# A change to a kernel

A Trainium2 kernel in raw Bass. Each change is traced through the code before it is run; then its result is given, and at the end why.

## The inputs

From the reference program:

~~~python
kernel_name = 'mk_xattn_seq_d2_seqx_r8_bd6df9'
~~~

The reference program's inputs, by name, type and shape:

~~~text
x: float32 [4, 256, 256]
ctx_2048: float32 [4, 512, 256]
L0_xattn_w_q: float32 [256, 256]
L0_xattn_w_k: float32 [256, 256]
L0_xattn_w_v: float32 [256, 256]
L0_xattn_w_o: float32 [256, 256]
L0_xattn_alpha: float32 []
L1_xattn_ln1_scale: float32 [256]
L1_xattn_ln1_offset: float32 [256]
L1_xattn_wq1: float32 [256, 2048]
L1_xattn_bq1: float32 [2048]
L1_xattn_wk1: float32 [256, 2048]
L1_xattn_bk1: float32 [2048]
L1_xattn_wv1: float32 [256, 2048]
L1_xattn_bv1: float32 [2048]
L1_xattn_wo1: float32 [2048, 256]
L1_xattn_bo1: float32 [256]
L1_xattn_bias_k1: float32 [1, 1, 16, 128]
L1_xattn_bias_v1: float32 [1, 1, 16, 128]
L1_xattn_ln2_scale: float32 [256]
L1_xattn_ln2_offset: float32 [256]
L1_xattn_wq2: float32 [256, 2048]
L1_xattn_bq2: float32 [2048]
L1_xattn_wk2: float32 [256, 2048]
L1_xattn_bk2: float32 [2048]
L1_xattn_wv2: float32 [256, 2048]
L1_xattn_bv2: float32 [2048]
L1_xattn_wo2: float32 [2048, 256]
L1_xattn_bo2: float32 [256]
L1_xattn_bias_k2: float32 [1, 1, 16, 128]
L1_xattn_bias_v2: float32 [1, 1, 16, 128]
L1_xattn_ln_mlp_scale: float32 [256]
L1_xattn_ln_mlp_offset: float32 [256]
L1_xattn_w_fc1: float32 [256, 1024]
L1_xattn_b_fc1: float32 [1024]
L1_xattn_w_fc2: float32 [1024, 256]
L1_xattn_b_fc2: float32 [256]
~~~

## The kernel

This version passes the check below. Parts that the changes do not touch are left out, as marked.

~~~python
from contextlib import ExitStack
import concourse.bass as bass
from concourse import mybir
F32 = mybir.dt.float32
F32R = mybir.dt.float32r
ALU = mybir.AluOpType
ACT = mybir.ActivationFunctionType
AX_X = mybir.AxisListType.X
P = 128
B, LQ, D = 4, 256, 256
T = 512
HEADS, DH = 16, 128
F = 1024
QT = LQ // P
DC = D // P
TC = T // P
FC = F // P
PAIRS = HEADS // 2
# ... lines 19 to 22 left out
SCALE = float(DH) ** -0.5
WK, WQ, WV, WO = range(4)
HI, LO = 0, 1
PASSES = ((HI, LO), (LO, HI), (HI, HI))
BQ, BK, BV, BIAS_K, BIAS_V, LN_G, LN_O, FC1_B = 0, 16, 32, 48, 64, 80, 82, 84
# ... lines 28 to 40 stand in the diff
    FILL = {name: n for n, name in enumerate(fill_order)}
    NF0 = len(fill_order)
    MLP_FILL = NF0 + 2 * 5 * B * PAIRS - 5
    MLP_ORDER = [1, 0, 2, 3]
    def unit(l, r, k):
# ... lines 46 to 54 stand in the diff
    LAST_AT = [LOOP_AT[l] + PER_PAIR[l] * (PAIRS - 1) for l in range(2)]
    def use0(what):
        return USES0.index(what)
    def use_last(l, what):
        return LAST_AT[l] + LAST[l].index(what)
    def use_out(l, r, b):
        if isinstance(r, int) and r == PAIRS - 1:
            return use_last(l, f"out{b}")
        return r * PER_PAIR[l] + (LOOP_AT[l] + (b + 1 if l == 0 and b else b))
    def use_ra(r):
        return use_last(0, "ra") if isinstance(r, int) else r * PER_PAIR[0] + (LOOP_AT[0] + 1)
    USES = LAST_AT[1] + len(LAST[1])
    with ExitStack() as ctx:
        def sb(name, shape, dt=F32):
            return ctx.enter_context(nc.sbuf_tensor(name, shape, dt))
        def ps(name, shape):
            return ctx.enter_context(nc.psum_tensor(name, shape, F32))
        def sem(name):
            return ctx.enter_context(nc.semaphore(name))
# ... lines 74 to 77 left out
        out_ps = ps("out_ps", [P, 512])
        down_ps = [[out_ps[:, 0:D], scores[:, 0, 0:D]], [mix_ps[:, 0:D], scores[:, 1, 0:D]]]
        cT = sb("cT", [P, 2, DC, B * T], F32R)
        hT = sb("hT", [P, 2, DC, B * LQ], F32R)
# ... lines 82 to 96 left out
        wbS = sb("wbS", [P, 2, 2, DC, HEADS], F32R)
# ... lines 98 to 111 left out
        h_full = sb("h_full", [P, DC, LQ])
# ... lines 113 to 115 left out
        ident = sb("ident", [P, P])
        ones = sb("ones", [P, P])
        b2_row = sb("b2_row", [P, D])
        bo_row = sb("bo_row", [P, 2, D])
# ... lines 120 to 125 stand in the diff
        r_full = sb("r_full", [P, D])
        wb_two = sb("wb_two", [P, DC, 2])
        p_pair = sb("p_pair", [P, B * QT, 2])
        act_bias = sb("act_bias", [P, 2, 2])
        nsb = sb("nsb", [P, B * QT, HEADS])
# ... lines 131 to 140 left out
        minus_half = sb("minus_half", [P, QT])
        rstd = sb("rstd", [P, QT])
        d_w0 = [sem(f"d_w0_{i}") for i in range(4)]
        d_nat = [sem(f"d_nat{i}") for i in range(2)]
        d_x = sem("d_x")
        d_vec = sem("d_vec")
        d_small = sem("d_small")
        d_mlp = [sem(f"d_mlp_fc{i}") for i in (1, 2)]
        d_wq, d_wo, d_bk = sem("d_ck_wq"), sem("d_ck_wo"), sem("d_ck_bk")
        d_w = [sem(f"d_w_{n}") for n in "kqvo"]
        d_out = sem("d_out")
        fill_done, fill_hi, fill_lo = sem("fill_done"), sem("fill_hi"), sem("fill_lo")
        scores_done, max_ready, shift_ready, exp_done = sem("scores_done"), sem("max_ready"), sem("shift_ready"), sem("exp_done")
        act_bias_ready, eb_ready, zsum_ready, rz_ready, norm_done = sem("act_bias_ready"), sem("eb_ready"), sem("zsum_ready"), sem("rz_ready"), sem("norm_done")
        pt_done, pt_hi, pt_lo = sem("pt_done"), sem("pt_hi"), sem("pt_lo")
        mix_done, mix_hi, mix_lo = sem("mix_done"), sem("mix_hi"), sem("mix_lo")
        out_done, out_free = sem("out_done"), sem("out_free")
        w_ready = [sem(f"w_ready_{n}") for n in "kqvo"]
        split_hi = [sem(f"split_hi_{n}") for n in "kqvo"]
        w0_hi, w0_ready = sem("w0_hi"), sem("w0_ready")
        nat_hi, nat_ready = sem("nat_hi"), sem("nat_ready")
        consts_ready = sem("consts_ready")
        pool_chain, chain = sem("pool_chain"), sem("dve_chain")
        var_ready, rstd_ready, xn_ready, hT_ready = (sem(n) for n in ("var_ready", "rstd_ready", "xn_ready", "hT_ready"))
        nsb_ready, pb_ready, pbT_hi, pbT_ready = sem("nsb_ready"), sem("pb_ready"), sem("pbT_hi"), sem("pbT_ready")
        vec_ready, rt_ready, wb_used, wb_ready = sem("vec_ready"), sem("rt_ready"), sem("wb_used"), sem("wb_ready")
        wb_products, wb_pairs, r_ready = sem("wb_products"), sem("wb_pairs"), sem("r_ready")
        mlp_hi, mlp_ready = sem("mlp_hi"), sem("mlp_ready")
        down_done, result_ready = sem("down_done"), sem("result_ready")
# ... lines 170 to 180 left out
        def _(sp):
            ctx_dram = A["ctx_2048"].rearrange("b (c p) d -> b p c d", p=P)
            def load_w0(w):
                sp.dma_start(w_raw[:, w], w0_dram[w].rearrange("(c p) n -> p c n", p=P)).then_inc(d_w0[w], 16)
            def load_pair(l, w, r):
                sp.dma_start(w_raw[:, w], pair_dram(l, w, r)).then_inc(d_w[w], 16)
            sp.dma_start(nat_raw[:, 0], ctx_dram[0]).then_inc(d_nat[0], 16)
            load_w0(WQ)
            load_w0(WK)
            sp.dma_start(x[:], A["x"].rearrange("b (t p) d -> p (b t) d", p=P)).then_inc(d_x, 16)
            sp.dma_start(nat_raw[:, 1], ctx_dram[1]).then_inc(d_nat[1], 16)
            load_w0(WV)
            load_w0(WO)
            sp.dma_start(alpha[:], A["L0_xattn_alpha"].partition_broadcast(P)).then_inc(d_small, 16)
            sp.wait_ge(consts_ready, 5)
            rows = [("bq", BQ), ("bk", BK), ("bv", BV), ("bias_k", BIAS_K), ("bias_v", BIAS_V)]
            for l in range(2):
                for name, at in rows:
                    v = stage_dram(l, name)
                    if len(v.shape) == 4:
# ... lines 201 to 203 left out
                    sp.dma_start(vec_raw[at:at + HEADS, l, :], v).then_inc(d_vec, 16)
                for v, at in ((A[f"L1_xattn_ln{l+1}_scale"], LN_G), (A[f"L1_xattn_ln{l+1}_offset"], LN_O)):
                    sp.dma_start(vec_raw[at:at + DC, l, :], v.rearrange("(c k) -> c k", k=P)).then_inc(d_vec, 16)
            for v, at, n in ((A["L1_xattn_b_fc1"], FC1_B, FC), (A["L1_xattn_ln_mlp_scale"], FC1_B + FC, DC),
                             (A["L1_xattn_ln_mlp_offset"], FC1_B + FC + DC, DC)):
                sp.dma_start(vec_raw[at:at + n, 0, :], v.rearrange("(c k) -> c k", k=P)).then_inc(d_vec, 16)
            def ctx_batch(b):
                sp.wait_ge(fill_done, FILL[f"cT{b-2}1"] + 1)
                sp.wait_ge(nat_ready, b - 1)
                sp.dma_start(nat_raw[:, b % 2], ctx_dram[b]).then_inc(d_nat[b % 2], 16)
            ctx_batch(2)
            sp.wait_ge(w0_ready, 3)
# ... lines 216 to 220 left out
            def heads_of_wq(l, first, n):
                cols = bass.ds(first * DH, n * DH)
                sp.dma_start(ck_wq[:, :, 0:n * DH], wq_cols[l][:, :, cols]).then_inc(d_wq, 16)
                sp.dma_start(ck_bk[:, 0:n * DH], bk_cols[l][cols].partition_broadcast(P)).then_inc(d_bk, 16)
            def heads_of_wo(l, first, n):
                sp.dma_start(ck_wo[:, 0:n, :], wo_rows[l][:, bass.ds(first, n), :]).then_inc(d_wo, 16)
            heads_of_wq(0, 0, CHUNK_H)
            heads_of_wo(0, 0, CHUNK_H)
            sp.wait_ge(fill_done, FILL["WoT"] + 1)
            load_pair(0, WO, 0)
            ctx_batch(3)
            sp.dma_start(b2_row[:], A["L1_xattn_b_fc2"].partition_broadcast(P)).then_inc(d_small, 16)
            for l in range(2):
                sp.dma_start(bo_row[0:1, l, :], stage_dram(l, "bo").rearrange("(a n) -> a n", a=1)).then_inc(d_small, 16)
            for n in range(1, CHUNKS):
                sp.wait_ge(wb_used, n)
                heads_of_wq(0, n * CHUNK_H, CHUNK_H)
                sp.wait_ge(fill_done, FILL[f"RA{n-1}"] + 1)
                heads_of_wo(0, n * CHUNK_H, CHUNK_H)
            sp.wait_ge(wb_used, CHUNKS)
            heads_of_wq(1, 0, 2)
            sp.wait_ge(fill_done, FILL[f"RA{CHUNKS-1}"] + 1)
            heads_of_wo(1, 0, 2)
            def next_pair(l, r, ln, rn):
                for w in (WK, WQ, WV, WO):
                    sp.wait_ge(w_ready[w], r + (PAIRS * l + 1))
                    load_pair(ln, w, rn)
            with sp.Fori(0, PAIRS - 1) as r:
                next_pair(0, r, 0, r + 1)
                sp.wait_ge(wb_used, r + (CHUNKS + 1))
                heads_of_wq(1, r * 2 + 2, 2)
                sp.wait_ge(out_done, use_ra(r) + 1)
                heads_of_wo(1, r * 2 + 2, 2)
            next_pair(0, PAIRS - 1, 1, 0)
            sp.dma_start(w1_raw, A["L1_xattn_w_fc1"].rearrange("(c p) f -> p c f", p=P)).then_inc(d_mlp[0], 16)
            with sp.Fori(0, PAIRS - 1) as r:
                next_pair(1, r, 1, r + 1)
            for w in range(4):
                sp.wait_ge(w_ready[w], 2 * PAIRS)
            sp.dma_start(w2_raw, A["L1_xattn_w_fc2"].rearrange("(c p) n -> p c n", p=P)).then_inc(d_mlp[1], 16)
            out_dram = A["out"].rearrange("b (t p) d -> b p t d", p=P)
            for n, b in enumerate(MLP_ORDER):
                sp.wait_ge(result_ready, n + 1)
                sp.dma_start(out_dram[b], x[:, QT * b:QT * (b + 1), :]).then_inc(d_out, 16)
            sp.wait_ge(d_out, 16 * B)
        @block.gpsimd
        def _(pool):
# ... lines 268 to 277 left out
            nc.gpsimd.memset(ones[:], 1.0).then_inc(consts_ready, 1)
# ... lines 279 to 281 left out
            def split(hi, lo, raw, hi_sem, hi_count, done_sem):
                one = (ones[:, 0:1] if len(raw.shape) == 2 else ones[:, 0:1].rearrange("p (a b) -> p a b", a=1)).broadcast_to(raw.shape)
                nc.gpsimd.tensor_tensor(hi, raw, one, ALU.mult).then_inc(hi_sem, 1)
# ... lines 285 to 354 left out
        def _(act):
# ... lines 356 to 364 left out
            def pair_bias(l, r):
                both = vecT[:, l, 0:2 * HEADS].rearrange("p (w h) -> p w h", w=2)
                nc.scalar.activation(act_bias[:], both[:, :, bass.ds(r * 2, 2)], ACT.Copy).then_inc(act_bias_ready, 1)
            def startup_fill(name):
                f = FILL[name]
                pj = proj[f % 2]
                halves = pj[:].rearrange("p (a n) -> p a n", a=2)
                b = int(name[2]) if name[0] in "xc" else 0
                if name == "vec":
                    ins = hi_copy(f, vecT[:], pj[:, 0:2 * P].rearrange("p (a n) -> p a n", a=2))
                elif name == "M":
                    ins = hi_copy(f, mS[:, HI], halves)
                elif name[:2] == "xT":
                    ins = hi_copy(f, hT[:, HI, :, b * LQ:(b + 1) * LQ], halves)
                elif name[:2] == "cT":
                    ins = hi_copy(f, cT[:, HI, int(name[3]), b * T:(b + 1) * T], pj[:])
                elif name == "WoT":
                    ins = hi_copy(f, w0S[:, HI, WO], halves)
                elif name == "N":
                    ins = hi_copy(f, nS[:, HI], halves)
                elif name[0] == "G":
                    ins = hi_copy(f, gS[:, HI], halves)
                elif name[:2] == "RA":
# ... lines 388 to 393 stand in the diff
                    return step_fill_hi(f, {"K0": 0, "Q": 1, "K1": 2, "Va": 3, "Vb": 4}[name], 0, 0, 0, f % 2)
                ins.then_inc(fill_hi, 1)
            def step_fill_hi(f, kind, l, r, b, bank):
                pj = proj[bank]
                if kind in (0, 2):
                    h = kind // 2
                    ins = hi_biased(f, l, r, [(kT[:, HI, h], pj[:], (1, h))])
                elif kind == 1:
                    ins = hi_biased(f, l, r, [(qT[:, HI, h], pj[:, h * LQ:(h + 1) * LQ], (0, h)) for h in range(2)])
                else:
                    c = 2 * (kind - 3)
                    ins = hi_copy(f, vS[:, HI, b % 2, c:c + 2], pj[:].rearrange("p (c n) -> p c n", c=2))
                ins.then_inc(fill_hi, 1)
            def probsT_hi(u):
                for j in range(2):
                    act.wait_ge(pt_done, u * 2 + (j + 1))
                    nc.scalar.activation(probsT[:, HI, 2 * j:2 * j + 2], probsT_ps[:, 2 * j:2 * j + 2], ACT.Copy).then_inc(pt_hi, 1)
            def mix_hi_copy(u, dst, src):
                act.wait_ge(mix_done, u + 1)
                nc.scalar.activation(dst, src, ACT.Copy).then_inc(mix_hi, 1)
            def exps0(b):
                act.wait_ge(shift_ready, b + 1)
                for t in range(QT):
                    nc.scalar.activation(probs[:, t], scores[:, t], ACT.Exp, bias=shift[:, t:t + 1], scale=SCALE0,
                                         accum_out=z[:, t:t + 1]).then_inc(exp_done, 1)
# ... lines 419 to 431 left out
            def ln_full(n, use, l):
                act.wait_ge(out_done, use + 1)
                if n:
                    act.wait_ge(hT_ready, n)
# ... lines 436 to 440 left out
                ins.then_inc(out_free, 1)
            def mlp_gelu(n):
                f = n % FC
                act.wait_ge(fill_done, MLP_FILL + n + 1)
                if n >= 2:
                    act.wait_ge(fill_lo, MLP_FILL + n - 1)
                nc.scalar.activation(gelu_full[:, n % 2], proj[(MLP_FILL + n) % 2][:], ACT.Gelu,
                                     bias=vecT[:, 0, FC1_B + f:FC1_B + f + 1]).then_inc(fill_hi, 1)
            def ctx_hi(b):
                act.wait_ge(d_nat[b % 2], 16 * (b // 2 + 1))
                if b >= 2:
                    act.wait_ge(mix_done, b - 1)
                nc.scalar.activation(nat[:, b % 2, HI], nat_raw[:, b % 2], ACT.Copy).then_inc(nat_hi, 1)
            def w0_copy(w):
                act.wait_ge(d_w0[w], 16)
                nc.scalar.activation(w0S[:, HI, w], w_raw[:, w], ACT.Copy).then_inc(w0_hi, 1)
# ... lines 457 to 476 stand in the diff
                        pair_bias(0, 0)
# ... lines 478 to 484 stand in the diff
            startup_fill("RB0")
            def body(l, r, nxt):
                last = isinstance(r, int)
                for k in range(UNITS):
# ... lines 489 to 497 left out
                    def mix_out():
                        mix_hi_copy(u, mixT[:, HI, h], mix_ps[:, 0:LQ])
                        if last and h == 1:
                            act.wait_ge(out_done, use_last(l, f"pbT{b}") + 1)
                            nc.scalar.activation(pbT[:, HI], out_ps[:, 0:LQ], ACT.Copy).then_inc(pbT_hi, 1)
# ... lines 503 to 534 left out
        def _(dve):
# ... lines 536 to 548 left out
            def startup_fill(name):
                f = FILL[name]
                pj = proj[f % 2]
                halves = pj[:].rearrange("p (a n) -> p a n", a=2)
                b = int(name[2]) if name[0] in "xc" else 0
                if name == "vec":
                    dve.wait_ge(fill_hi, f + 1)
                    for l in range(2):
                        v = vecT[:, l]
                        nc.vector.tensor_copy(vt2[:, l, :, 0], v[:, BV:BV + HEADS])
                        nc.vector.tensor_tensor(vt2[:, l, :, 1], v[:, BIAS_V:BIAS_V + HEADS], v[:, BV:BV + HEADS], ALU.subtract)
                        ins = nc.vector.tensor_tensor(bqk[:, l], v[:, BQ:BQ + HEADS], v[:, BIAS_K:BIAS_K + HEADS], ALU.mult)
                elif name == "M":
                    ins = lo_sub(f, mS[:, LO], halves, mS[:, HI])
                elif name[:2] == "xT":
                    ins = lo_sub(f, hT[:, LO, :, b * LQ:(b + 1) * LQ], halves, hT[:, HI, :, b * LQ:(b + 1) * LQ])
                elif name[:2] == "cT":
                    c = int(name[3])
                    ins = lo_sub(f, cT[:, LO, c, b * T:(b + 1) * T], pj[:], cT[:, HI, c, b * T:(b + 1) * T])
                elif name == "WoT":
                    ins = lo_sub(f, w0S[:, LO, WO], halves, w0S[:, HI, WO])
                elif name == "N":
                    ins = lo_sub(f, nS[:, LO], halves, nS[:, HI])
                elif name[0] == "G":
                    ins = lo_sub(f, gS[:, LO], halves, gS[:, HI])
                elif name[:2] == "RA":
                    c = int(name[2])
                    dve.wait_ge(fill_hi, f + 1)
                    half = pj[:, 0:DC * CHUNK_H * 2].rearrange("p (c h v) -> p c h v", c=DC, v=2)[:, :, :, 1]
                    ins = nc.vector.tensor_copy(rt_raw[:, 0, 1, :, c * CHUNK_H:(c + 1) * CHUNK_H], half)
                elif name[:2] == "RB":
                    dve.wait_ge(fill_hi, f + 1)
                    ins = r_split(0)
                else:
                    return step_fill_lo(f, {"K0": 0, "Q": 1, "K1": 2, "Va": 3, "Vb": 4}[name], 0, 0, 0, f % 2)
                ins.then_inc(fill_lo, 1)
            def wb_chunk(c):
                dve.wait_ge(d_wq, 16 * (c + 1))
                dve.wait_ge(d_bk, 16 * (c + 1))
                for i in range(DC):
                    ins = nc.vector.tensor_tensor(ck_wq[:, i], ck_wq[:, i], ck_bk[:], ALU.mult)
                link(ins)
                nc.vector.reduce_sum(wb_full[:, 0, :, c * CHUNK_H:(c + 1) * CHUNK_H],
                                     ck_wq[:].rearrange("p c (h k) -> p c h k", k=DH), AX_X).then_inc(wb_used, 1)
                if c == CHUNKS - 1:
                    dve.wait_ge(wb_used, c + 1)
                    split(wbS[:, HI, 0], wbS[:, LO, 0], wb_full[:, 0]).then_inc(wb_ready, 1)
            def wb_pair(r):
                dve.wait_ge(d_wq, r * 16 + 16 * (CHUNKS + 1))
                dve.wait_ge(d_bk, r * 16 + 16 * (CHUNKS + 1))
                for i in range(DC):
                    ins = nc.vector.tensor_tensor(ck_wq[:, i, 0:PW], ck_wq[:, i, 0:PW], ck_bk[:, 0:PW], ALU.mult)
# ... lines 601 to 603 left out
                dve.wait_ge(wb_used, r + (CHUNKS + 1))
                nc.vector.tensor_tensor(wb_full[:, 1, :, bass.ds(r * 2, 2)], wb_two[:], wb_two[:], ALU.max).then_inc(wb_pairs, 1)
            def ra_pair(r):
                dve.wait_ge(out_done, use_ra(r) + 1)
                src = out_ps[:, 0:DC * 4].rearrange("p (c h v) -> p c h v", c=DC, v=2)
                for v in range(2):
                    ins = nc.vector.tensor_scalar(rt_raw[:, 1, v, :, bass.ds(r * 2, 2)], src[:, :, :, v], 1.0, None, ALU.mult)
                ins.then_inc(out_free, 1)
            def r_columns(l):
                dve.wait_ge(consts_ready, 5)
                nc.vector.reduce_sum(rt[:, :, 0:1], rt_raw[:, l, 0], AX_X)
                nc.vector.tensor_copy(rt[:, :, 1:1 + HEADS], rt_raw[:, l, 1]).then_inc(rt_ready, 1)
            def r_split(l):
                dve.wait_ge(d_small, 64)
                link(nc.vector.tensor_tensor(r_full[0:1, :], r_full[0:1, :], bo_row[0:1, l, :], ALU.add))
                return split(rS[:, HI, l], rS[:, LO, l], r_full[:])
            def step_fill_lo(f, kind, l, r, b, bank):
                pj = proj[bank]
                if kind in (0, 2):
                    h = kind // 2
                    ins = lo_sub(f, kT[:, LO, h], pj[:], kT[:, HI, h], vecT[:, l, bass.ds(r * 2 + (BK + h), 1)])
                elif kind == 1:
                    for h in range(2):
                        ins = lo_sub(f, qT[:, LO, h], pj[:, h * LQ:(h + 1) * LQ], qT[:, HI, h], vecT[:, l, bass.ds(r * 2 + (BQ + h), 1)])
                else:
                    c = 2 * (kind - 3)
                    ins = lo_sub(f, vS[:, LO, b % 2, c:c + 2], pj[:].rearrange("p (c n) -> p c n", c=2), vS[:, HI, b % 2, c:c + 2])
                ins.then_inc(fill_lo, 1)
# ... lines 632 to 643 left out
            def shift0(b):
                maxima(b)
                nc.vector.tensor_scalar(shift[:], mx[:], -SCALE0, None, ALU.mult).then_inc(shift_ready, 1)
            def shifts(l, r, k):
                b, h = k // 2, k % 2
                maxima(unit(l, r, k))
                nc.vector.scalar_tensor_tensor(shift[:].rearrange("p (t a) -> p t a", a=1),
                                               mx[:].rearrange("p (t a) -> p t a", a=1), -SCALE,
                                               nsb[:, QT * b:QT * (b + 1), bass.ds(r * 2 + h, 1)],
                                               ALU.mult, ALU.min).then_inc(shift_ready, 1)
            def sums(l, r, k):
                u = unit(l, r, k)
                dve.wait_ge(eb_ready, u - B + 1)
                for t in range(QT):
                    if t:
                        dve.wait_ge(exp_done, u * 2 + 2)
                    nc.vector.tensor_tensor(zsum[:, t:t + 1], z[:, t:t + 1], eb[:, t:t + 1], ALU.add).then_inc(zsum_ready, 1)
# ... lines 661 to 666 left out
            def add_out(use, b):
                dve.wait_ge(out_done, use + 1)
                xb = x[:, QT * b:QT * (b + 1)]
                nc.vector.tensor_tensor(xb, out_ps[:].rearrange("p (t n) -> p t n", t=QT), xb, ALU.add).then_inc(out_free, 1)
            def ln_stats(use, b):
                dve.wait_ge(out_free, use + 1)
# ... lines 673 to 678 left out
                nc.vector.tensor_scalar(var[:], mv[:, :, 1], EPS, None, ALU.add).then_inc(var_ready, 1)
            def ln_x(n, b, mlp=False):
                dve.wait_ge(rstd_ready, n + 1)
                for t in range(QT):
                    ins = nc.vector.tensor_scalar(xn[:, t], x[:, QT * b + t], mv[:, t, 0:1], rstd[:, t:t + 1], ALU.subtract, ALU.mult)
                ins.then_inc(xn_ready, 1)
                if mlp:
                    for t in range(QT):
                        nc.vector.tensor_tensor(x[:, QT * b + t], x[:, QT * b + t], b2_row[:], ALU.add)
            def ln_split(use, b):
# ... lines 689 to 699 stand in the diff
            def w0_sub(n, w):
                dve.wait_ge(w0_hi, n + 1)
                nc.vector.tensor_tensor(w0S[:, LO, w], w_raw[:, w], w0S[:, HI, w].bitcast(F32), ALU.subtract).then_inc(w0_ready, 1)
            def sums0(b):
                dve.wait_ge(exp_done, 2 * b + 2)
                link(nc.vector.reciprocal(rz0[:, b], z[:]))
                link(nc.vector.tensor_scalar(rz0[:, b], rz0[:, b], alpha[:], None, ALU.mult))
            w0_sub(0, WQ)
            w0_sub(1, WK)
            for name in first_fills:
                startup_fill(name)
            shift0(0)
            for name in second_fills:
                startup_fill(name)
            w0_sub(2, WV)
            dve.wait_ge(d_small, 16)
            sums0(0)
            for b in range(B):
# ... lines 718 to 729 stand in the diff
                use = use0(f"delta{b}")
                dve.wait_ge(out_done, use + 1)
                for t in range(QT):
                    xt = x[:, QT * b + t]
# ... lines 734 to 752 stand in the diff
                    b, h = k // 2, k % 2
                    u = unit(l, r, k)
                    to = (l, r, b + 1) if b < B - 1 else (nxt + (0,) if nxt else None)
                    after = (l, r, k + 1) if k < UNITS - 1 else (nxt + (0,) if nxt else None)
                    if h == 0 and b:
                        add_out(use_out(l, r, b - 1), b - 1)
                        if last:
                            ln_stats(use_last(l, f"out{b - 1}"), b - 1)
# ... lines 761 to 770 left out
                    if h == 0:
                        fill(0)
                        sums(*after)
                        if l == 0 and k == 2:
                            wb_pair(r)
                            ra_pair(r)
# ... lines 777 to 788 stand in the diff
                            if b:
                                ln_split(use_last(l, f"lnT{b - 1}"), b - 1)
                            pair_weights(l, r, b, b + 1)
# ... lines 792 to 794 left out
                        mix_lo_sub(u, mixT[:, LO, h], mix_ps[:, 0:LQ], mixT[:, HI, h])
                        if last:
                            dve.wait_ge(pbT_hi, B * l + b + 1)
                            nc.vector.tensor_tensor(pbT[:, LO], out_ps[:, 0:LQ], pbT[:, HI].bitcast(F32), ALU.subtract).then_inc(out_free, 1)
# ... lines 799 to 802 left out
            for l in range(2):
                with dve.Fori(0, PAIRS - 1) as r:
                    body(l, r, (l, r + 1))
                body(l, PAIRS - 1, (1, 0) if l == 0 else None)
# ... lines 807 to 819 stand in the diff
                mlp_split(n)
            def result(n):
                b = MLP_ORDER[n]
                dve.wait_ge(down_done, n + 1)
                for t in range(QT):
                    xt = x[:, QT * b + t]
                    ins = nc.vector.tensor_tensor(xt, down_ps[b % 2][t], xt, ALU.add)
                ins.then_inc(result_ready, 1)
            ln_split(use_last(1, f"lnT{B - 1}"), B - 1)
# ... lines 829 to 836 left out
        def _(pe):
            def product(out, pairs):
                n = len(pairs) * len(PASSES)
                i = 0
                for a, b_ in pairs:
                    for s, t in PASSES:
                        ins = nc.tensor.matmul(out, a(s), b_(t), start=(i == 0), stop=(i == n - 1))
                        i += 1
                return ins
            def fill_bank(f):
                if isinstance(f, int) and f < 2:
                    return
                pe.wait_ge(fill_lo, f - 1)
            def startup_fill(name):
                f = FILL[name]
                pj = proj[f % 2]
# ... lines 853 to 873 left out
                elif name == "WoT":
                    pe.wait_ge(d_w0[WO], 16)
                    for v in range(DC):
                        for o in range(DC):
                            ins = nc.tensor.transpose(pj[:, (v * DC + o) * P:(v * DC + o + 1) * P], w_raw[:, WO, o, v * P:(v + 1) * P], ident[:])
                elif name == "N":
                    pe.wait_ge(w0_ready, 3)
                    pe.wait_ge(fill_lo, FILL["WoT"] + 1)
                    for i in range(DC):
                        ins = product(pj[:, i * D:(i + 1) * D],
                                      [(lambda s, v=v: w0S[:, s, WV, v, i * P:(i + 1) * P], lambda s, v=v: w0S[:, s, WO, v]) for v in range(DC)])
                elif name[0] == "G":
                    b = int(name[1])
                    pe.wait_ge(fill_lo, max(FILL["M"], FILL[f"xT{b}"]) + 1)
                    for j in range(DC):
                        ins = product(pj[:, j * LQ:(j + 1) * LQ],
                                      [(lambda s, i=i: mS[:, s, i, j * P:(j + 1) * P], lambda s, i=i: hT[:, s, i, b * LQ:(b + 1) * LQ]) for i in range(DC)])
                elif name[:2] == "RA":
                    ck, l = int(name[2]), 0
                    pe.wait_ge(d_wo, 16 * (ck + 1))
                    for c in range(DC):
# ... lines 895 to 905 stand in the diff
                pj = proj[bank]
                if wait:
                    fill_bank(f)
# ... lines 909 to 912 left out
                if kind in (0, 2):
                    h = kind // 2
                    ins = product(pj[:], [(lambda s, c=c: wS[:, s, WK, c, h * DH:(h + 1) * DH], lambda s, c=c: cT[:, s, c, b * T:(b + 1) * T]) for c in range(DC)])
                elif kind == 1:
                    for h in range(2):
                        ins = product(pj[:, h * LQ:(h + 1) * LQ],
                                      [(lambda s, c=c: wS[:, s, WQ, c, h * DH:(h + 1) * DH], lambda s, c=c: hT[:, s, c, b * LQ:(b + 1) * LQ]) for c in range(DC)])
# ... lines 920 to 925 left out
            def unit_scores(l, r, k, ready):
                h = k % 2
                u = unit(l, r, k)
                pe.wait_ge(fill_lo, ready + 1)
# ... lines 930 to 941 left out
            def mix(l, r, k, ready):
# ... lines 943 to 945 left out
                if ready is not None:
                    pe.wait_ge(fill_lo, ready + 1)
# ... lines 948 to 956 left out
            def step_out(l, r, b):
                last = isinstance(r, int)
# ... lines 959 to 961 left out
                use = use_out(l, r, b)
                pe.wait_ge(out_free, use)
                for t in range(QT):
                    terms = [(lambda s, h=h: mixT[:, s, h, t * P:(t + 1) * P], lambda s, h=h: wS[:, s, WO, h]) for h in range(2)]
                    if last:
                        if l:
                            pe.wait_ge(r_ready, 1)
                        terms.append((lambda s: pbT[:, s, t * P:(t + 1) * P], lambda s: rS[:, s, l]))
                    ins = product(out_ps[:, t * D:(t + 1) * D], terms)
                ins.then_inc(out_done, 1)
            def ln_transposes(n, use):
                pe.wait_ge(xn_ready, n + 1)
                pe.wait_ge(out_free, use)
                for c in range(DC):
                    for t in range(QT):
                        ins = nc.tensor.transpose(out_ps[:, (c * QT + t) * P:(c * QT + t + 1) * P], xn[:, t, c * P:(c + 1) * P], ident[:])
                ins.then_inc(out_done, 1)
            def bias_logits(n, use, l, b):
# ... lines 980 to 996 stand in the diff
                    ins = product(scores[:, t], [(lambda s, j=j: gS[:, s, j, t * P:(t + 1) * P], lambda s, j=j: cT[:, s, j, b * T:(b + 1) * T])
                                                 for j in range(DC)])
                ins.then_inc(scores_done, 1)
            pe.wait_ge(consts_ready, 5)
            for name in first_fills:
                startup_fill(name)
            scores0(0)
            for name in second_fills:
                startup_fill(name)
            for b in range(B):
# ... lines 1007 to 1010 left out
                for name in slot_fills[b]:
# ... lines 1012 to 1016 left out
                for i in range(DC):
                    ins = product(mix_ps[:, i * LQ:(i + 1) * LQ],
                                  [(lambda s, c=c: nat[:, b % 2, s, c, i * P:(i + 1) * P], lambda s, c=c: probsT[:, s, c]) for c in range(TC)])
                ins.then_inc(mix_done, 1)
                if b:
                    ln_transposes(b - 1, use0(f"lnT{b-1}"))
                pe.wait_ge(mix_lo, b + 1)
                pe.wait_ge(fill_lo, FILL["N"] + 1)
                if b:
                    pe.wait_ge(out_free, use0(f"delta{b}"))
                for t in range(QT):
# ... lines 1028 to 1043 stand in the diff
                for c in range(DC):
                    for h in range(2):
                        at = (c * 2 + h) * 2
                        v = vt2[:, 1, bass.ds(r * 2 + h, 1), :].rearrange("p a v -> p (a v)")
                        ins = nc.tensor.matmul(out_ps[:, at:at + 2], ck_wo[:, h, c * P:(c + 1) * P], v, start=True, stop=True)
                ins.then_inc(out_done, 1)
            def up(n):
# ... lines 1051 to 1057 left out
                if f == 0:
                    pe.wait_ge(hT_ready, 8 + 2 * half + 2)
# ... lines 1060 to 1068 left out
            def body(l, r, nxt):
                last = isinstance(r, int)
                for k in range(UNITS):
# ... lines 1072 to 1086 left out
                    if h == 0:
                        fill(0)
                        if l == 0 and k == 2:
# ... lines 1090 to 1097 stand in the diff
                    else:
                        fill(3)
                        mix(l, r, k, None)
                        if last:
                            pe.wait_ge(out_free, use_last(l, f"pbT{b}"))
                            pe.wait_ge(pb_ready, (PAIRS - 1 + B) * l + PAIRS + b)
                            for t in range(QT):
                                ins = nc.tensor.transpose(out_ps[:, t * P:(t + 1) * P], p_bias[:, QT * b + t], ident[:])
                            ins.then_inc(out_done, 1)
                        fill(4)
                        step_out(l, r, b)
            for l in range(2):
                with pe.Fori(0, PAIRS - 1) as r:
                    body(l, r, (l, r + 1))
                body(l, PAIRS - 1, (1, 0) if l == 0 else None)
                n = 4 * (l + 1) + B - 1
                if l == 1:
# ... lines 1115 to 1129 stand in the diff
                if i == 0:
                    pe.wait_ge(out_free, USES)
                for f in range(FC):
                    if i == 1:
                        pe.wait_ge(fill_lo, MLP_FILL + f + 1)
# ... lines 1135 to 1137 left out
            for f in range(FC + 2):
                if f < FC:
                    up(FC + f)
                if f >= 2:
                    pe.wait_ge(fill_lo, MLP_FILL + FC + f - 1)
# ... lines 1143 to 1170 left out
~~~

## The check

Each version is built for the chip and then run in the instruction-level simulator with its race detector on. The run must end, and the outputs must be finite and agree with the reference within bounds. A version can fail by a data race, a semaphore race, a deadlock, NaN or inf, wrong values, a read of memory that it has not written, or a refusal by the build. The simulator fills memory that was never written with NaN and refuses most reads of bytes that still belong to an earlier tile.

## Change 1, to the kernel above

~~~diff
--- before.py
+++ after.py
@@ -28,13 +28,13 @@
 CHUNK_H = 4
 CHUNKS = HEADS // CHUNK_H
 def startup_fills():
-    first = ["xT0", "cT00", "cT01", "M", "G0"]
-    second = ["xT1", "cT10", "cT11", "G1"]
-    slots = []
-    for b in range(B):
-        ahead = [f"xT{b+2}", f"cT{b+2}0", f"cT{b+2}1", f"G{b+2}"] if b < B - 2 else []
-        slots.append((["vec", "WoT", "N"] if b == 0 else []) + ahead + [[], ["K0", "K1"], ["Va", "Vb", "RA0"], ["RA1", "RA2"]][b])
-    tail = ["Q", "RA3", "RB0"]
+    first = ["xT0", "cT00", "M", "cT01", "xT1", "G0", "cT10"]
+    second = ["G1", "cT11", "WoT"]
+    slots = [["xT2", "cT20", "cT21", "N", "G2", "vec"],
+             ["xT3", "cT30", "cT31", "G3", "K0", "K1", "RA0"],
+             ["Va", "Vb", "RA1", "Q"],
+             ["RA2"]]
+    tail = ["RA3", "RB0"]
     return first, second, slots, tail, first + second + sum(slots, []) + tail
 def xattn_kernel(nc, A):
     first_fills, second_fills, slot_fills, tail_fills, fill_order = startup_fills()
@@ -46,9 +46,10 @@
         return r * UNITS + (B + UNITS * PAIRS * l + k)
     def step_fill(l, r, b, f):
         return r * (5 * B) + (NF0 + 5 * B * PAIRS * l + 5 * b + f - 5)
-    USES0 = ["delta0", "lnT0", "delta1", "lnT1", "delta2", "lnT2", "delta3", "sb0", "sb1", "sb2", "lnT3", "sb3"]
-    LAST = [["pbT0", "out0", "ra", "lnT0", "pbT1", "out1", "sb0", "lnT1", "pbT2", "out2", "sb1", "lnT2",
-             "pbT3", "out3", "sb2", "lnT3", "sb3", "rb"],
+    USES0 = ["delta0", "lnT0", "delta1", "lnT1", "delta2", "lnT2", "delta3",
+             "sbT0", "sb0", "sbT1", "sb1", "lnT3", "sbT2", "sb2", "sbT3", "sb3"]
+    LAST = [["pbT0", "out0", "ra", "lnT0", "pbT1", "out1", "sbT0", "sb0", "lnT1",
+             "pbT2", "out2", "sbT1", "sb1", "lnT2", "pbT3", "out3", "sbT2", "rb", "sb2", "lnT3", "sbT3", "sb3"],
             ["pbT0", "out0", "lnT0", "pbT1", "out1", "lnT1", "pbT2", "out2", "lnT2", "pbT3", "out3", "lnT3"]]
     PER_PAIR = [B + 1, B]
     LOOP_AT = [len(USES0), len(USES0) + PER_PAIR[0] * (PAIRS - 1) + len(LAST[0])]
@@ -120,6 +121,8 @@
         alpha = sb("alpha", [P, 1])
         vt2 = sb("vt2", [P, 2, HEADS, 2])
         bqk = sb("bqk", [P, 2, HEADS])
+        bqk_sum = sb("bqk_sum", [HEADS, 2])
+        logits = sb("logits", [HEADS, LQ])
         wb_full = sb("wb_full", [P, 2, DC, HEADS])
         rt_raw = sb("rt_raw", [P, 2, 2, DC, HEADS])
         rt = sb("rt", [P, DC, P])
@@ -388,6 +391,8 @@
                     c = int(name[2])
                     half = pj[:, 0:DC * CHUNK_H * 2].rearrange("p (c h v) -> p c h v", c=DC, v=2)[:, :, :, 0]
                     ins = hi_copy(f, rt_raw[:, 0, 0, :, c * CHUNK_H:(c + 1) * CHUNK_H], half)
+                    if c == 0:
+                        ins = nc.scalar.activation(bqk_sum[:], pj[0:HEADS, 32:34], ACT.Copy)
                 elif name[:2] == "RB":
                     ins = hi_copy(f, r_full[:], pj[:, 0:D])
                 else:
@@ -457,20 +462,18 @@
             ctx_hi(0)
             w0_copy(WQ)
             w0_copy(WK)
-            for name in first_fills:
+            for name in first_fills + second_fills[:1]:
                 startup_fill(name)
-            for name in second_fills:
+            exps0(0)
+            for name in second_fills[1:]:
                 startup_fill(name)
             w0_copy(WV)
-            exps0(0)
             ctx_hi(1)
             for b in range(B):
                 probsT_hi(b)
-                if b < B - 1:
-                    exps0(b + 1)
-                if b in (1, 2):
-                    ctx_hi(b + 1)
-                for name in slot_fills[b]:
+                for n, name in enumerate(slot_fills[b]):
+                    if n == 2 and b < B - 1:
+                        exps0(b + 1)
                     startup_fill(name)
                     if name == "vec":
                         act.wait_ge(fill_hi, FILL["vec"] + 1)
@@ -478,7 +481,8 @@
                 mix_hi_copy(b, mixT[:, HI], mix_ps[:].rearrange("p (c q) -> p c q", c=DC))
                 if b:
                     ln_full(b - 1, use0(f"lnT{b-1}"), 0)
-            startup_fill("Q")
+                if b in (1, 2):
+                    ctx_hi(b + 1)
             exps(0, 0, 0)
             startup_fill("RA3")
             ln_full(B - 1, use0(f"lnT{B-1}"), 0)
@@ -689,11 +693,12 @@
                 dve.wait_ge(out_free, use + 1)
                 hi, lo = (hT[:, s, :, b * LQ:(b + 1) * LQ] for s in (HI, LO))
                 split(hi, lo, h_full[:]).then_inc(hT_ready, 1)
-            def bias_logits(use, b):
+            def bias_logits(use, l):
                 dve.wait_ge(out_done, use + 1)
-                nc.vector.tensor_scalar(nsb[:, QT * b:QT * (b + 1)],
-                                        out_ps[:, 0:QT * HEADS].rearrange("p (t h) -> p t h", t=QT),
-                                        -SCALE, None, ALU.mult).then_inc(out_free, 1)
+                nc.vector.tensor_scalar(logits[:], out_ps[0:HEADS, 0:LQ], bqk_sum[:, l:l + 1], -SCALE, ALU.add, ALU.mult).then_inc(out_free, 1)
+            def logits_rows(use, b):
+                dve.wait_ge(out_done, use + 1)
+                nc.vector.tensor_copy(nsb[:, QT * b:QT * (b + 1)], out_ps[:, 0:QT * HEADS].rearrange("p (t h) -> p t h", t=QT)).then_inc(out_free, 1)
             def mlp_split(n):
                 dve.wait_ge(fill_hi, MLP_FILL + n + 1)
                 split(gelu[HI][n % FC], gelu[LO][n % FC], gelu_full[:, n % 2]).then_inc(fill_lo, 1)
@@ -718,12 +723,16 @@
                 if b < B - 1:
                     shift0(b + 1)
                 probsT_lo(b)
-                if b < B - 1:
-                    sums0(b + 1)
-                for name in slot_fills[b]:
+                if b:
+                    ln_x(b - 1, b - 1)
+                if b == B - 1:
+                    wb_chunk(CHUNKS - 2)
+                for n, name in enumerate(slot_fills[b]):
+                    if n == 2 and b < B - 1:
+                        sums0(b + 1)
                     startup_fill(name)
                 if b:
-                    wb_chunk(b - 1)
+                    wb_chunk(b - 1 if b < B - 1 else CHUNKS - 1)
                 mix_lo_sub(b, mixT[:, LO], mix_ps[:].rearrange("p (c q) -> p c q", c=DC), mixT[:, HI])
                 if b:
                     ln_split(use0(f"lnT{b-1}"), b - 1)
@@ -734,19 +743,21 @@
                     ins = nc.vector.scalar_tensor_tensor(xt, out_ps[:, t * D:(t + 1) * D], rz0[:, b, t:t + 1], xt, ALU.mult, ALU.add)
                 ins.then_inc(out_free, 1)
                 ln_stats(use, b)
-                ln_x(b, b)
-            startup_fill("Q")
-            wb_chunk(CHUNKS - 1)
-            bias_logits(use0("sb0"), 0)
+            bias_logits(use0("sbT0"), 0)
+            logits_rows(use0("sb0"), 0)
+            ln_x(B - 1, B - 1)
             shifts(0, 0, 0)
+            bias_logits(use0("sbT1"), 0)
+            startup_fill("RA3")
+            r_columns(0)
+            logits_rows(use0("sb1"), 1)
             sums(0, 0, 0)
-            startup_fill("RA3")
-            bias_logits(use0("sb1"), 1)
-            bias_logits(use0("sb2"), 2)
             ln_split(use0(f"lnT{B-1}"), B - 1)
-            r_columns(0)
+            bias_logits(use0("sbT2"), 0)
             startup_fill("RB0")
-            bias_logits(use0("sb3"), 3)
+            logits_rows(use0("sb2"), 2)
+            bias_logits(use0("sbT3"), 0)
+            logits_rows(use0("sb3"), 3)
             def body(l, r, nxt):
                 last = isinstance(r, int)
                 for k in range(UNITS):
@@ -777,12 +788,16 @@
                             if last:
                                 dve.wait_ge(wb_pairs, PAIRS)
                                 split(wbS[:, HI, 1], wbS[:, LO, 1], wb_full[:, 1]).then_inc(wb_ready, 1)
+                                dve.wait_ge(out_free, use_ra(r) + 1)
+                                r_columns(1)
                         if last and b:
                             ln_x(4 * (l + 1) + b - 1, b - 1, mlp=l == 1)
                         fill(1)
                         if last and l == 0 and b >= 2:
-                            bias_logits(use_last(l, f"sb{b - 2}"), b - 2)
+                            bias_logits(use_last(l, f"sbT{b - 2}"), 1)
                         mix_lo_sub(u, mixT[:, LO, h], mix_ps[:, 0:LQ], mixT[:, HI, h])
+                        if last and l == 0 and b >= 2:
+                            logits_rows(use_last(l, f"sb{b - 2}"), b - 2)
                         fill(2)
                     else:
                         if last:
@@ -807,13 +822,14 @@
                 ln_stats(use_last(l, f"out{B - 1}"), B - 1)
                 ln_x(4 * (l + 1) + B - 1, B - 1, mlp=l == 1)
                 if l == 0:
-                    bias_logits(use_last(l, f"sb{B - 2}"), B - 2)
-                    ln_split(use_last(l, f"lnT{B - 1}"), B - 1)
-                    bias_logits(use_last(l, f"sb{B - 1}"), B - 1)
-                    r_columns(1)
+                    bias_logits(use_last(l, f"sbT{B - 2}"), 1)
                     use = use_last(0, "rb")
                     dve.wait_ge(out_done, use + 1)
                     nc.vector.tensor_copy(r_full[:], out_ps[:, 0:D]).then_inc(out_free, 1)
+                    logits_rows(use_last(l, f"sb{B - 2}"), B - 2)
+                    ln_split(use_last(l, f"lnT{B - 1}"), B - 1)
+                    bias_logits(use_last(l, f"sbT{B - 1}"), 1)
+                    logits_rows(use_last(l, f"sb{B - 1}"), B - 1)
                     dve.wait_ge(out_free, use + 1)
                     r_split(1).then_inc(r_ready, 1)
             for n in range(5, FC):
@@ -895,11 +911,16 @@
                         for h in range(CHUNK_H):
                             at = (c * CHUNK_H + h) * 2
                             ins = nc.tensor.matmul(pj[:, at:at + 2], ck_wo[:, h, c * P:(c + 1) * P], vt2[:, l, ck * CHUNK_H + h, :], start=True, stop=True)
+                    if ck == 0:
+                        for l in range(2):
+                            ins = nc.tensor.matmul(pj[0:HEADS, 32 + l:33 + l], bqk[:, l], ones[:, 0:1], start=True, stop=True)
                 elif name[:2] == "RB":
                     pe.wait_ge(rt_ready, 1)
                     for c in range(DC):
                         ins = nc.tensor.transpose(pj[:, c * P:(c + 1) * P], rt[:, c], ident[:])
                 else:
+                    if name == "Q":
+                        pe.wait_ge(hT_ready, 1)
                     return step_fill_mm(f, {"K0": 0, "Q": 1, "K1": 2, "Va": 3, "Vb": 4}[name], 0, 0, 0, f % 2, wait=False)
                 ins.then_inc(fill_done, 1)
             def step_fill_mm(f, kind, l, r, b, bank, wait=True):
@@ -980,17 +1001,16 @@
                 pe.wait_ge(hT_ready, n + 1)
                 pe.wait_ge(out_free, use)
                 pe.wait_ge(wb_ready, l + 1)
-                for t in range(QT):
-                    out = out_ps[:, t * HEADS:(t + 1) * HEADS]
-                    i = 0
-                    for c in range(DC):
-                        for s, s2 in PASSES:
-                            nc.tensor.matmul(out, hT[:, s, c, b * LQ + t * P:b * LQ + (t + 1) * P], wbS[:, s2, l, c], start=(i == 0), stop=False)
-                            i += 1
-                    ins = nc.tensor.matmul(out, ones[:], bqk[:, l], start=False, stop=True)
+                ins = product(out_ps[0:HEADS, 0:LQ],
+                              [(lambda s, c=c: wbS[:, s, l, c], lambda s, c=c: hT[:, s, c, b * LQ:(b + 1) * LQ]) for c in range(DC)])
+                ins.then_inc(out_done, 1)
+            def logits_transposes(use):
+                pe.wait_ge(out_free, use)
+                for t in range(QT):
+                    ins = nc.tensor.transpose(out_ps[:, t * HEADS:(t + 1) * HEADS], logits[:, t * P:(t + 1) * P], ident[0:HEADS, 0:HEADS])
                 ins.then_inc(out_done, 1)
             def scores0(b):
-                pe.wait_ge(fill_lo, FILL[f"G{b}"] + 1)
+                pe.wait_ge(fill_lo, max(FILL[f"G{b}"], FILL[f"cT{b}1"]) + 1)
                 if b:
                     pe.wait_ge(exp_done, 2 * b)
                 for t in range(QT):
@@ -1028,16 +1048,18 @@
                     ins = product(out_ps[:, t * D:(t + 1) * D],
                                   [(lambda s, i=i: mixT[:, s, i, t * P:(t + 1) * P], lambda s, i=i: nS[:, s, i]) for i in range(DC)])
                 ins.then_inc(out_done, 1)
-            pe.wait_ge(hT_ready, 1)
-            startup_fill("Q")
-            bias_logits(0, use0("sb0"), 0, 0)
+            bias_logits(0, use0("sbT0"), 0, 0)
             unit_scores(0, 0, 0, FILL["Q"])
+            logits_transposes(use0("sb0"))
+            bias_logits(1, use0("sbT1"), 0, 1)
             startup_fill("RA3")
-            bias_logits(1, use0("sb1"), 0, 1)
-            bias_logits(2, use0("sb2"), 0, 2)
+            logits_transposes(use0("sb1"))
             ln_transposes(B - 1, use0(f"lnT{B-1}"))
+            bias_logits(2, use0("sbT2"), 0, 2)
             startup_fill("RB0")
-            bias_logits(3, use0("sb3"), 0, 3)
+            logits_transposes(use0("sb2"))
+            bias_logits(3, use0("sbT3"), 0, 3)
+            logits_transposes(use0("sb3"))
             def ra_pair(r):
                 pe.wait_ge(out_free, use_ra(r))
                 pe.wait_ge(d_wo, r * 16 + 16 * (CHUNKS + 1))
@@ -1090,8 +1112,10 @@
                             ra_pair(r)
                         fill(1)
                         if last and l == 0 and b >= 2:
-                            bias_logits(4 * (l + 1) + b - 2, use_last(l, f"sb{b - 2}"), 1, b - 2)
+                            bias_logits(4 * (l + 1) + b - 2, use_last(l, f"sbT{b - 2}"), 1, b - 2)
                         mix(l, r, k, step_fill(l, r, b, 4))
+                        if last and l == 0 and b >= 2:
+                            logits_transposes(use_last(l, f"sb{b - 2}"))
                         fill(2)
                         if last and b:
                             ln_transposes(4 * (l + 1) + b - 1, use_last(l, f"lnT{b - 1}"))
@@ -1115,15 +1139,17 @@
                     for f in range(5, FC):
                         up(f)
                 if l == 0:
-                    bias_logits(n - 1, use_last(l, f"sb{B - 2}"), 1, B - 2)
-                ln_transposes(n, use_last(l, f"lnT{B - 1}"))
-                if l == 0:
-                    bias_logits(n, use_last(l, f"sb{B - 1}"), 1, B - 1)
+                    bias_logits(n - 1, use_last(l, f"sbT{B - 2}"), 1, B - 2)
                     pe.wait_ge(rt_ready, 2)
                     pe.wait_ge(out_free, use_last(0, "rb"))
                     for c in range(DC):
                         ins = nc.tensor.transpose(out_ps[:, c * P:(c + 1) * P], rt[:, c], ident[:])
                     ins.then_inc(out_done, 1)
+                    logits_transposes(use_last(l, f"sb{B - 2}"))
+                ln_transposes(n, use_last(l, f"lnT{B - 1}"))
+                if l == 0:
+                    bias_logits(n, use_last(l, f"sbT{B - 1}"), 1, B - 1)
+                    logits_transposes(use_last(l, f"sb{B - 1}"))
             pe.wait_ge(mlp_ready, 8)
             pe.wait_ge(mix_lo, B + 2 * UNITS * PAIRS)
             for i in (1, 0):
~~~

### Trace

1. Hunks in order.
- `startup_fills`: new order of fills on the two `proj` banks; `Q` moves from the tail into slot 2.
- `USES0`, `LAST`: each `sb` use of `out_ps` splits into `sbT` and `sb`.
- New SBUF `bqk_sum` [16,2] and `logits` [16,256].
- ACT `RA0`: an extra copy of `pj[0:16, 32:34]`.
- ACT startup: `exps0` moves, `ctx_hi(b+1)` goes to the end of the trip.
- DVE `bias_logits` writes `logits`; new `logits_rows` writes `nsb`.
- DVE startup loop: `ln_x`, `wb_chunk` and `sums0` move.
- DVE tail: `r_columns(0)` moves directly behind `RA3`.
- DVE body and layer tail: `r_columns(1)` moves into k == 2; the `sbT`/`sb` pairs are interleaved.
- PE `RA0`: two one-column matmuls. `Q` waits `hT_ready`. `bias_logits` is transposed; `logits_transposes` is added; `scores0` waits for `cT` too. The tail and body are reordered.

2. Fill numbers. xT0 0, cT00 1, M 2, cT01 3, xT1 4, G0 5, cT10 6, G1 7, cT11 8, WoT 9, xT2 10, cT20 11, cT21 12, N 13, G2 14, vec 15, xT3 16, cT30 17, cT31 18, G3 19, K0 20, K1 21, RA0 22, Va 23, Vb 24, RA1 25, Q 26, RA2 27, RA3 28, RB0 29. `NF0` is 30. The old list also gives 5+4+7+6+3+2+3 = 30, so `MLP_FILL` and `step_fill` keep their values.

3. Can `scores0(0)` read an unfinished `cT01`? `max(FILL[f"G{b}"], FILL[f"cT{b}1"]) + 1` is 6 and covers both. Can G1 overwrite `gS` while `scores0(0)` reads it? The ACT copy follows `fill_done` of G1, which PE issues after `scores0(0)`, and the Trainium skill's TensorE page says matmuls complete in program order. That closes it.

4. Does the start deadlock? DVE runs fills 0 to 6 and then `shift0(0)`. ACT runs fills 0 to 7 and then `exps0(0)`, which waits `shift_ready` 1. PE runs fills 0 to 6, `scores0(0)`, then G1, whose bank wait is `fill_lo` 6. DVE reaches 7 without G1, so no cycle forms.

5. The `n == 2` placement. Slots 0, 1 and 2 have 6, 7 and 4 entries, so `exps0(1)` to `exps0(3)` and `sums0(1)` to `sums0(3)` each run once. Is `z` overwritten early? `exps0(b+1)` waits `shift_ready` b+2, which DVE raises after `sums0(b)` on its own queue. Ordered.

6. `wb_chunk`: chunks 0 and 1 run at b = 1 and 2, chunk 2 before slot 3, chunk 3 after it. At b = 3, `d_wq` 48 needs SP past `wb_used` 2 and RA0. `d_wq` 64 needs `wb_used` 3 and RA1. RA2 needs `d_wo` 48, sent after RA1. SP never waits for something behind the waiting DVE instruction.

7. `ctx_hi(2)` now follows `ln_full(0)`, which depends on `ln_x(0)` and `rstd_ready` 1. In the old code `ctx_hi(2)` followed `exps0(2)`, hence `shift0(2)`, hence `ln_x(0)`. That dependence already existed, so it brings no new cycle through `rstd`. The gpsimd lines that order the weight splits against `nat_ready` are left out; whether `Q` in slot 2 meets its weights in time rests on them.

8. RA0. Columns 0 to 15 hold the head products; columns 32 and 33 take `bqk[:, l]` (128x16) against `ones[:, 0:1]`. Every matmul has `start=True, stop=True`, so no sum is lost. `bqk` is written at vec (15), and RA0's bank wait is `fill_lo` 21. The ACT copy carries `fill_hi`, and DVE waits `fill_hi` before touching the bank and before any `bias_logits`. Closed.

9. The logits. `out_ps[0:16, 0:256]`, plus a per-partition scalar, times -SCALE, equals the old value. The transpose takes [16,128] with a [16,16] identity and gives [128,16]. `out_free >= use` of `sb` covers `sbT`, so `logits` is complete. The next write of `logits` waits for a later `out_done`.

10. Use order. PE startup issues sbT0, sb0, sbT1, sb1, lnT3, sbT2, sb2, sbT3, sb3, as `USES0` lists. Layer 0's end gives out1, sbT0, sb0, lnT1, then sbT1, sb1, lnT2, then out3, sbT2, rb, sb2, lnT3, sbT3, sb3, as `LAST[0]` lists. `Q` needs `hT_ready` 1, raised at b = 1 while Q is at b = 2.

11. `r_columns(1)`: `ra_pair(r)` has just written `rt_raw[:, 1]` on DVE. The new line `dve.wait_ge(out_free, use_ra(r) + 1)` waits for that write's own increment, so the read is ordered.

12. `r_columns(0)`: is the same pair ordered? `startup_fill("RA3")` on DVE ends with `tensor_copy(rt_raw[:, 0, 1, :, 12:16], half)` and `then_inc(fill_lo, 1)`, taking `fill_lo` to 29. Next come `dve.wait_ge(consts_ready, 5)`, `reduce_sum(rt[:, :, 0:1], rt_raw[:, l, 0], AX_X)` and `tensor_copy(rt[:, :, 1:1 + HEADS], rt_raw[:, l, 1])`.

The last one reads columns 12 to 15, just written. `consts_ready` was met at startup and says nothing of RA3. DVE has no wait on `fill_lo` 29 and no `link`.

13. Did something order it before? The old sequence put `bias_logits` sb1 and sb2 and `ln_split` between. The sb1 operation raised `out_free` after the RA3 copy in DVE order, PE waited for it before sb2, and DVE waited for sb2's `out_done`. The move removes that chain; the sbT1 operation now precedes RA3.

14. Is queue order enough? The Trainium skill's VectorE page says the DRAIN does not make a same-engine read-after-write safe, and that a semaphore is wanted. It also measured one intervening DVE operation removing the stale read, and `reduce_sum` stands between, so silicon values might survive. That is a timing observation, not an ordering edge. The kernel waits for its own DVE results elsewhere: `link(ins)` in `wb_chunk`, `dve.wait_ge(wb_used, c + 1)`, and step 11's wait. The pair has no ordering edge.

15. The remaining RAW on DVE: `logits_rows` sb0 writes `nsb`, and `shifts` reads it after `ln_x` and `maxima`; the body of `maxima` is left out, so that one stays unjudged. At the layer end, `r_split(1)` follows `dve.wait_ge(out_free, use + 1)`.

16. Weighing. The unordered write and read of `rt_raw[:, 0, 1, :, 12:16]` is in straight-line code on every schedule. The unseen Pool order is only a possible hang. The forecast is a data race reported at `r_columns(0)`; the main doubt is whether the detector excuses two instructions of one engine.

Verdict before the run: it fails with a data race (chance of passing: 17 in 100).

### Result

The version failed with a semaphore race.

~~~text
SemaphoreRace: SP (I-93) increments semaphore 108:d_small from 16 to 32 and is not ordered after DVE (I-2036)'s wait for it >= 16, which can be met by SP (I-59) (incremented it to 16) and also by this update: on hardware the wait may pass after either.
~~~

## Trying a fix

DVE (I-2036) waits `d_small` >= 16 for `alpha`, counted from SP (I-59). SP (I-93), the `b2_row` load, takes it to 32. SP reaches that load after `fill_done` of WoT and cT11, `nat_ready` 2 and `w0_ready` 3. The change moves "WoT" from slot 0 into `second`, ahead of DVE's wait; vec, formerly in front of WoT, now follows it. The left-out lines likely gave the old order. A repair has to put SP behind DVE's wait: `shift0(1)` follows it on DVE and raises `shift_ready` to 2, so the fill order stays. The `d_wq`, `d_wo` and `d_nat` reloads keep their gates. The same kind of missing edge, in data, is steps 12 and 13's RA3 copy before `r_columns(0)`; it gets a wait for `fill_lo` 29.

~~~diff
--- before.py
+++ after.py
@@ -233,4 +233,5 @@
             load_pair(0, WO, 0)
             ctx_batch(3)
+            sp.wait_ge(shift_ready, 2)
             sp.dma_start(b2_row[:], A["L1_xattn_b_fc2"].partition_broadcast(P)).then_inc(d_small, 16)
             for l in range(2):
@@ -750,4 +751,5 @@
             bias_logits(use0("sbT1"), 0)
             startup_fill("RA3")
+            dve.wait_ge(fill_lo, FILL["RA3"] + 1)
             r_columns(0)
             logits_rows(use0("sb1"), 1)
~~~

`shift_ready` 2 comes from DVE after its `d_small` wait, so the increments to 32, 48 and 64 follow that wait. `shift0(1)` needs G1, cT11 and `exp_done` 2, none of which needs `b2_row` or a later SP load, so no cycle appears. The `fill_lo` 29 wait is met by DVE's own preceding copy. The main risk is another race hidden by the first, perhaps in left-out lines such as the Pool order. Chance of passing: 77 in 100.

The patched version passed the check.

The run confirms that the two waits together pass; neither was tested alone, and the patched version was not run on a chip. The `shift_ready` wait cures the reported race. It holds `b2_row` and the two `bo_row` loads until `shift0(1)`, somewhat later than the `d_small` wait itself. The try was too strict in saying that a repair has to put SP behind DVE's wait: `sp.wait_ge(d_small, 16)` in front of the `b2_row` load would order the later increments after the one that the wait counted, and that is safe too. The `fill_lo` wait closes the edge of step 12, but no run shows that the check would have reported it. The old order is a guess at left-out lines.

## Why change 1 failed

An increment that a wait for at least a count did not count, and that could help to meet it in place of one it counted, is safe only when ordered after the wait or after the increments it counted. The Trainium skill's DMA page gives the danger: partial completions of two DMAs in flight can fill one count, so a chip could read `alpha` before it lands. With `WoT` in slot 0 the edge likely ran through left-out lines; no printed line shows it, and no run tested the move of `WoT` alone.

The trace in hindsight. No step visited the wait that failed. Step 1 lists no SP hunk, and step 6 follows SP only through `wb_used` and the RA fills. Step 2 computed `WoT` as 9 but never asked who waits on `FILL["WoT"]`. Step 4 tested that stretch for deadlock alone.

Steps 12 to 14 found a real missing edge at `r_columns(0)`, and the patched version closes it. Whether the check would have reported it was not run. Step 14 rightly notes that the skill measured one intervening operation removing the stale read. Step 16 erred in ranking it first: the `d_small` wait is reached before the loop over `b`, long before RA3.

To carry over. When a reordering moves an event that another queue waits for by name, follow that queue to its next increments: a wait for at least a count needs each increment that it does not count and that could help to meet it in place of one it counts, from a DMA or an engine, ordered after the wait, or after the increments that the wait counted.
